# A change to a kernel

A Trainium2 kernel in raw Bass. Each change is traced through the code before it is run; then its result is given, and at the end why.

## The inputs

The reference program's inputs, by name, type and shape:

~~~text
L0_attn_x: float32 [2, 512, 256]
L0_attn_qkv_w: float32 [3072, 256]
L0_attn_qkv_b: float32 [3072]
L0_attn_out_w: float32 [256, 2048]
L0_attn_out_b: float32 [256]
L0_attn_sinks: float32 [32]
L0_ffn_ln1_w: float32 [256]
L0_ffn_wq: float32 [256, 2048]
L0_ffn_wk: float32 [256, 512]
L0_ffn_wv: float32 [256, 512]
L0_ffn_wo: float32 [2048, 256]
L0_ffn_ln2_w: float32 [256]
L0_ffn_gate_w: float32 [256, 8]
L0_ffn_w1: float32 [8, 256, 1024]
L0_ffn_w2: float32 [8, 1024, 256]
L0_ffn_w3: float32 [8, 256, 1024]
L0_c: float32 [2, 256]
L0_wmod: float32 [256, 1536]
~~~

## The kernel

This version passes the check below. Parts that the changes do not touch are left out, as marked.

~~~python
from contextlib import ExitStack
import concourse.bass as bass
from concourse import mybir
F32 = mybir.dt.float32
F32R = mybir.dt.float32r
U32 = mybir.dt.uint32
I32 = mybir.dt.int32
ALU = mybir.AluOpType
ACT = mybir.ActivationFunctionType
P = 128
BATCH, SEQ, D = 2, 512, 256
NT = BATCH * SEQ // P
TB = SEQ // P
KC = D // P
HD = 64
NKV, QM = 8, 4
HQ = QM * HD
QKV = HQ + 2 * HD
NE, FF = 8, 1024
NF = FF // P
# ... lines 21 to 27 stand in the diff
NMOD = 6 * D
class Layer:
    def __init__(self, window, unit_base, kt_base, by_vector):
        self.window = window
        self.by_vector = by_vector
        self.unit_base, self.kt_base = unit_base, kt_base
        self.keys = [min(t + 1, 2) if window else t + 1 for t in range(TB)]
        self.kt_round = sum(self.keys) * BATCH
    def ntiles(self, s):
# ... lines 37 to 45 left out
        before = sum(self.keys[i % TB] for i in range(s % NT)) + s // NT * self.kt_round
# ... lines 47 to 51 left out
def exists(g, s):
    return not isinstance(g, int) or 0 <= NT * g + s < NT * NKV
def wait(eng, sem, value):
    if not isinstance(value, int) or value > 0:
        eng.wait_ge(sem, value)
def rounds(eng, step):
    for s in range(-2, NT):
        step(0, s)
    with eng.Fori(1, NKV - 1) as g:
# ... lines 61 to 64 left out
def build(nc, x, w_attn, wo_attn, b_attn, outb, sinks, w_ffn, wo_ffn, ln1, ln2, gate, w_moe,
          cT, wmod, rope_cos, rope_sin, mask_win, mask_causal, ident, expert_ids, before, xg, yg, out):
# ... lines 67 to 69 left out
    with ctx:
        def sb(name, shape, dt=F32):
            return ctx.enter_context(nc.sbuf_tensor(name, shape, dt))
# ... lines 73 to 75 left out
        def sem(name):
            return ctx.enter_context(nc.semaphore(name))
        N_CONST = 12
        idn = sb("idn", [P, P])
        sink_b = sb("sink_b", [P, NKV * QM])
        outb_b = sb("outb_b", [P, D])
        ln1_b = sb("ln1_b", [P, D])
        ln2_b = sb("ln2_b", [P, D])
        ids = sb("ids", [P, NE])
        modb = sb("modb", [P, BATCH, NMOD])
        xN = sb("xN", [P, NT, D])
        uN = sb("uN", [P, NT, D])
        yN = sb("yN", [P, NT, D])
        hb = sb("hb", [P, 2, D])
        hTh = sb("hTh", [P, KC, NT * P], F32R)
        hTl = sb("hTl", [P, KC, NT * P], F32R)
        pick = sb("pick", [33, P], F32R)
        t1 = sb("t1", [P, QM + 1, HD])
        mrawV = sb("mrawV", [P, EV])
        biasraw = mrawV[0:33, 0:NKV * QKV]
# ... lines 96 to 120 left out
        woraw = sb_att("woraw", [P, 2 * D])
# ... lines 122 to 129 left out
        woh = sb_att("woh", [P, 2 * 2 * D], F32R)
        wol = sb_att("wol", [P, 2 * 2 * D], F32R)
        bufA = sb_att("bufA", [P, EW], F32R)
        bufB = sb_att("bufB", [P, EW], F32R)
# ... lines 134 to 166 left out
        slotf = sb("slotf", [P, NT, NE])
        chosen = sb("chosen", [P, 2, NT, NE])
        slotr = sb("slotr", [P, 2 * NT])
        slots = sb("slots", [P, 2 * NT], U32)
        slots_out = sb("slots_out", [P, 2 * NT], U32)
        order = sb("order", [P, 2, NT])
        share = sb("share", [P, 2, NT])
        bound = sb("bound", [P, NT])
        above = sb("above", [P, NE, NT])
        ntil = sb("ntil", [P, NE])
        base = sb("base", [P, NE + 1])
# ... lines 178 to 192 stand in the diff
        psX = [bank("psX0"), bank("psX1")]
        psO = bank("psO")
# ... lines 195 to 208 stand in the diff
        st_zero = sem("st_zero")
        st_xg = sem("st_xg")
        st_y = sem("st_y")
        st_out = sem("st_out")
        v_seq = sem("v_seq")
        a_sq = sem("a_sq")
        v_u = sem("v_u")
        a_bias = sem("a_bias")
        a_yi = sem("a_yi")
# ... lines 218 to 260 left out
        s_X = sem("s_X")
        a_ph = sem("a_ph")
        v_pl = sem("v_pl")
        s_PV = sem("s_PV")
        a_oh = sem("a_oh")
        v_ol = sem("v_ol")
        s_Y = sem("s_Y")
        v_y = sem("v_y")
        s_rt = sem("s_rt")
# ... lines 270 to 279 stand in the diff
        m_up = sem("m_up")
# ... lines 281 to 307 stand in the diff
        def _(sp):
            sp.dma_start(cS[:, :], cT).then_inc(ld_c, 16)
            sp.dma_start(wmod_s, wmod).then_inc(ld_c, 16)
            sp.dma_start(xN[:, :, :], x.rearrange("b (t p) d -> p (b t) d", p=P)).then_inc(ld_x, 16)
            sp.dma_start(wraw[:, :], w_attn[0]).then_inc(ld_w, 16)
            sp.dma_start(woraw[:, :], wo_attn[0]).then_inc(ld_wo, 16)
            for dst, src in ((idn, ident), (mwin, mask_win), (mcau, mask_causal)):
                sp.dma_start(dst[:, :], src).then_inc(ld_k, 16)
            for dst, src in ((cosw, rope_cos), (sinw, rope_sin), (graw, gate)):
                sp.dma_start(dst[:, :, :], src).then_inc(ld_k, 16)
            for dst, src in ((sink_b, sinks), (outb_b, outb), (ln1_b, ln1), (ln2_b, ln2), (ids, expert_ids)):
                sp.dma_start(dst[:, :], src.partition_broadcast(P)).then_inc(ld_k, 16)
            sp.dma_start(biasraw, b_attn.partition_broadcast(33)).then_inc(ld_k, 16)
            for n, (w_d, wo_d) in enumerate(((w_attn, wo_attn), (w_ffn, wo_ffn))):
                def load_round(g):
                    done = 3 * (NKV * n + g)
                    wait(sp, g_w, done)
                    sp.dma_start(wraw[:, :], w_d[bass.ds(g, 1)].rearrange("o p n -> (o p) n")).then_inc(ld_w, 16)
                    sp.dma_start(woraw[:, :], wo_d[bass.ds(g, 1)].rearrange("o p n -> (o p) n")).then_inc(ld_wo, 16)
                if n > 0:
                    load_round(0)
                else:
                    sp.wait_ge(g_zero, 1)
                    for rows, signal in ((xg, st_zero), (yg, st_y)):
                        sp.dma_start(rows.rearrange("(t p) d -> p t d", p=P),
                                     uN[:, 0:1, :].broadcast_to([P, MAXT + 2, D])).then_inc(signal, 16)
# ... lines 334 to 352 stand in the diff
                sp.dma_start(out[t // TB, t % TB * P:(t % TB + 1) * P, :], xN[:, t, :]).then_inc(st_out, 16)
            sp.wait_ge(st_out, 16 * NT)
        @block.gpsimd
        def _(pool):
            G = nc.gpsimd
            GA, GB = modb[:, :, 2 * D:3 * D], modb[:, :, 5 * D:6 * D]
            gsign = cB[:, :, :].rearrange("p n q -> p (n q)").rearrange("p (b d) -> p b d", b=BATCH)
            done = [0]
            def link(ins):
                done[0] += 1
                ins.then_inc(g_seq, 1)
                pool.wait_ge(g_seq, done[0])
            def gate_rows(m):
                link(G.tensor_scalar(gsign, m, 0.0, 2.0, ALU.is_ge, ALU.mult))
                link(G.tensor_scalar(gsign, gsign, 1.0, None, ALU.subtract))
                link(G.tensor_tensor(m, m, gsign, ALU.mult))
                link(G.tensor_scalar(m, m, 0.25, None, ALU.max))
                link(G.tensor_tensor(m, m, gsign, ALU.mult))
            G.memset(uN[:, 0, :], 0.0).then_inc(g_zero, 1)
            G.memset(bufB[:, 0:2 * NT * 3 * HD].bitcast(F32), 0.0).then_inc(p_init, 1)
            for L in (LA, LB):
                n = 0 if L is LA else 1
                def split_piece(g, piece, L=L, n=n):
                    r = NKV * n + g
                    if piece < 2:
                        wait(pool, ld_w, 16 * (r + 1))
                        wait(pool, s_proj, L.unit(g - 2, NT - 1))
                        at = parity(g) * (KC * QKV) + piece * QKV
                        hi, lo, raw = wh[:, bass.ds(at, QKV)], wl[:, bass.ds(at, QKV)], wraw[:, piece * QKV:(piece + 1) * QKV]
                    else:
                        wait(pool, ld_wo, 16 * (r + 1))
                        wait(pool, s_Y, L.unit(g - 2, NT - 1))
                        at = parity(g) * 2 * D
                        hi, lo, raw = woh[:, bass.ds(at, 2 * D)], wol[:, bass.ds(at, 2 * D)], woraw[:, :]
                    apart(pool)
                    nc.gpsimd.tensor_copy(hi, raw).then_inc(g_hi, 1)
                    wait(pool, g_hi, 3 * r + piece + 1)
                    apart(pool)
                    nc.gpsimd.tensor_tensor(lo, raw, hi, ALU.subtract).then_inc(g_w, 1)
                def step(g, s, L=L):
                    if L is LA and exists(g, s):
                        wait(pool, v_max, L.head(g, s, QM - 1))
                        wait(pool, a_es, L.unit(g, s - 4))
                        apart(pool)
                        nc.gpsimd.tensor_tensor(esin[:, s % 4, :], sink_b[:, bass.ds(g * QM, QM)],
                                                nmax[:, s % 4, :], ALU.add).then_inc(g_es, 1)
                    if L is LA and exists(g, s + 2):
                        wait(pool, v_rope, L.unit(g, s + 2))
                        wait(pool, qk_lo, L.unit(g, s + 1))
                        nc.gpsimd.tensor_tensor(qk[:, :, :], t1[:, :, :], t2[:, :, :], ALU.add).then_inc(g_add, 1)
                        wait(pool, g_add, L.unit(g, s + 2))
                        wait(pool, s_tk, L.unit(g, s))
                        k2 = qk[:, QM, :].unsqueeze(1).broadcast_to([P, 2, HD])
                        apart(pool)
# ... lines 407 to 409 left out
                        nc.gpsimd.tensor_tensor(qn[:, s % 2, :, 1, :], qk[:, 0:QM, :], qn[:, s % 2, :, 0, :],
                                                ALU.subtract)
                        nc.gpsimd.tensor_tensor(kn[:, s % 2, 1, :, :], k2, kn[:, s % 2, 0, :, :],
                                                ALU.subtract).then_inc(qk_lo, 1)
                    if s in (0, 1, 2) and exists(g, NT):
                        split_piece(g + 1, s)
                for piece in range(3):
                    split_piece(0, piece)
                pool.wait_ge(v_mod, 2 * BATCH if L is LA else 3 * BATCH)
                pool.wait_ge(s_mod, 3 * BATCH)
                gate_rows(GA if L is LA else GB)
                rounds(pool, step)
                if L is LA:
                    for t in range(NT):
# ... lines 424 to 440 stand in the diff
                for i in range(2):
# ... lines 442 to 454 stand in the diff
                    nc.gpsimd.indirect_dma_start(dst[:, t, :], None, yg[:, :],
                                                 bass.IndirectOffsetOnAxis(ap=slots_out[:, n:n + 1], axis=0))\
                      .then_inc(ld_g[i][t], 16)
        @block.tensor
        def _(pe):
            mm = nc.tensor.matmul
            pe.wait_ge(v_cb, KC * BATCH)
            pe.wait_ge(ld_c, 32)
            for n in range(BATCH * 3):
                c, b = n // BATCH, n % BATCH
                wait(pe, v_mod, n - 1)
                for k in range(KC):
                    last = mm(psS[n % 2][:, :], cB[:, k * BATCH + b, :], wmod_s[:, k, c * 512:(c + 1) * 512],
                              start=(k == 0), stop=(k == KC - 1))
                last.then_inc(s_mod, 1)
            def to_features(phase, behind=None):
                for t in range(NT):
# ... lines 472 to 475 left out
                    src = hAll[:, t, :] if phase == 2 else hb[:, t % 2, :]
                    wait(pe, v_htl, n + 1 - 2)
                    for k in range(KC):
                        last = nc.tensor.transpose(psX[t % 2][:, k * P:(k + 1) * P], src[:, k * P:(k + 1) * P],
                                                   idn[:, :])
# ... lines 481 to 483 left out
            def attention(L, phase):
                def scores(g, s, j):
# ... lines 486 to 491 left out
                    for c in range(2):
                        last = mm(psS[j % 2][:, 0:n], qT[:, s % NT, j * P:(j + 1) * P], kT[:, c, k0:k0 + n],
                                  start=(c == 0), stop=(c == 1))
                    last.then_inc(s_S, 1)
                def turn_probs(g, s, k):
# ... lines 497 to 501 left out
                    for j in range(QM):
                        last = nc.tensor.transpose(psX[slot][:, j * P:(j + 1) * P],
                                                   probs[:, s % 4, j, k * P:(k + 1) * P], idn[:, :])
                    last.then_inc(s_X, 1)
                def values(g, s, k):
# ... lines 507 to 514 left out
                    for v, pT in ((0, pTh), (1, pTh), (0, pTl)):
                        for r in range(2):
                            lhsT = vpad[:, v, kv, HD:3 * HD] if r == 0 else vpad[:, v, kv, 0:2 * HD]
                            last = mm(psO[:, 0:2 * P], lhsT, pairs(pT)[:, r],
# ... lines 519 to 521 left out
                def project(g, s):
# ... lines 523 to 527 left out
                    if isinstance(g, int) and g == 0 and 0 <= s < NT:
                        pe.wait_ge(v_htl, NT * phase + s + 1)
                    at = parity(g + s // NT) * (KC * QKV)
                    t = s % NT
                    n = 0
                    for k in range(KC):
                        for a, w in ((hTh, wh), (hTl, wh), (hTh, wl)):
                            n += 1
                            last = mm(psP[:, 0:QKV], a[:, k, t * P:(t + 1) * P], w[:, bass.ds(at + k * QKV, QKV)],
                                      start=(n == 1), stop=(n == 3 * KC and L is LB))
                    if L is LA:
                        last = mm(psP[:, 0:QKV], pick[:, :], bias[:, bass.ds((g + s // NT) * QKV, QKV)],
                                  start=False, stop=True)
                    last.then_inc(s_proj, 1)
                def turn_q(g, s):
                    wait(pe, qk_lo, L.unit(g, s))
                    wait(pe, v_tk, L.unit(g, s - 1))
                    for j in range(QM):
                        last = nc.tensor.transpose(psT[:, j * P:(j + 1) * P],
                                                   qn[:, s % 2, j, :, :].rearrange("p c d -> p (c d)").bitcast(F32),
                                                   idn[:, :])
                    last.then_inc(s_tq, 1)
                def turn_k(g, s):
                    wait(pe, a_tq, L.unit(g, s))
                    for c in range(2):
                        kk = kn[:, s % 2, c, :, :].rearrange("p r d -> p (r d)").bitcast(F32)
                        last = nc.tensor.transpose(psT[:, c * P:(c + 1) * P], kk, idn[:, :])
                    last.then_inc(s_tk, 1)
                def out_project(g, s):
# ... lines 557 to 562 left out
                    at = parity(g2) * 2 * D
                    n = 0
                    for i in range(2):
                        for a, w in ((oh, woh), (ol, woh), (oh, wol)):
                            n += 1
                            last = mm(psY[:, 0:D], a[:, s % 2, i * P:(i + 1) * P], w[:, bass.ds(at + i * D, D)],
# ... lines 569 to 637 left out
            def logits(t):
# ... lines 639 to 642 left out
                for k in range(KC):
                    for a in (hTh, hTl):
                        n += 1
                        last = mm(psY[:, t * 2 * NE:(t + 1) * 2 * NE], a[:, k, t * P:(t + 1) * P], gw[:, k, :],
                                  start=(t == 0 and n == 1), stop=(n == 2 * KC), skip_group_check=True)
                last.then_inc(s_rt, 1)
            to_features(2, logits)
            logits(NT - 2)
            logits(NT - 1)
            pe.wait_ge(v_pick, 1)
            pe.wait_ge(ld_before, 16)
            picks = picked[:, :, :].rearrange("p t e -> p (t e)")
            mm(psO[:, 0:NT * NE], before_s[:, :], picks, start=True, stop=True)
# ... lines 656 to 709 stand in the diff
            act.wait_ge(ld_c, 32)
            nc.scalar.activation(cE[:, :], cS[:, :], ACT.Exp, scale=-1.0).then_inc(a_ec, 1)
            def roots(n):
                act.wait_ge(v_var, n + 1)
                nc.scalar.activation(sd[:, :], vare[:, :], ACT.Sqrt).then_inc(a_root, 1)
            def features_hi(phase):
                for t in range(NT):
                    n = NT * phase + t
                    act.wait_ge(s_ht, n + 1)
                    copy(hTh[:, :, t * P:(t + 1) * P], psX[t % 2][:, 0:D].rearrange("p (k n) -> p k n", k=KC))\
                        .then_inc(a_hth, 1)
            def attention(L):
# ... lines 722 to 741 left out
                def probs_hi(g, s, k):
# ... lines 743 to 745 left out
                    copy(pTh[:, slot, :], psX[slot][:, :]).then_inc(a_ph, 1)
                def out_hi(g, s):
                    wait(act, s_PV, L.kt_all(g, s))
                    wait(act, s_Y, L.unit(g, s - 2))
                    copy(oh[:, s % 2, :], psO[:, 0:2 * P]).then_inc(a_oh, 1)
                def project_hi(g, s):
                    wait(act, s_proj, L.unit(g, s))
                    if L is LB:
                        wait(act, s_tk, L.unit(g, s - 2))
                        copy(qn[:, s % 2, :, 0, :], psP[:, 0:HQ].rearrange("p (h d) -> p h d", d=HD))
                        copy(kn[:, s % 2, 0, :, :], psP[:, HQ:HQ + HD].unsqueeze(1).broadcast_to([P, 2, HD]))\
# ... lines 757 to 760 left out
                    copy(vpad[:, 0, s % NT, HD:2 * HD], psP[:, HQ + HD:QKV]).then_inc(a_vh, 1)
                def write_qT(g, s):
                    wait(act, s_tq, L.unit(g, s))
                    wait(act, s_S, L.head(g - 1, s, QM - 1))
                    copy(qT[:, s % NT, :], psT[:, :]).then_inc(a_tq, 1)
# ... lines 766 to 824 left out
            copy(bias[:, :], biasraw).then_inc(a_bias, 1)
            copy(yN[:, :, :], outb_b[:, :].unsqueeze(1).broadcast_to([P, NT, D])).then_inc(a_yi, 1)
            def squares(ready):
                for t in range(NT):
                    act.wait_ge(*ready(t))
# ... lines 830 to 832 left out
            attention(LA)
            roots(1)
            squares(lambda t: (v_u, t + 1))
            roots(2)
            features_hi(1)
            attention(LB)
            squares(lambda t: (v_y, LB.unit(NKV - 1, t)))
            roots(3)
# ... lines 841 to 888 stand in the diff
        def _(dve):
            V = nc.vector
            reached = {}
            def link(ins, signal=v_seq):
                reached[signal.name] = reached.get(signal.name, 0) + 1
                ins.then_inc(signal, 1)
                dve.wait_ge(signal, reached[signal.name])
            def layer_norm(src, n):
# ... lines 897 to 904 left out
                link(V.tensor_scalar(vare[:, :], mv[:, :, 1], EPS, None, ALU.add), v_var)
# ... lines 906 to 910 left out
            link(V.tensor_scalar(cD[:, :], cE[:, :], 1.0, None, ALU.add))
            link(V.reciprocal(cR[:, :], cD[:, :]))
            link(V.tensor_tensor(cD[:, :], cS[:, :], cR[:, :], ALU.mult))
            for n in range(KC * BATCH):
                link(V.tensor_scalar(cB[:, n, :], ones[:, :], cD[:, n:n + 1], None, ALU.mult), v_cb)
            def modulation_rows(n):
                c, b = n // BATCH, n % BATCH
                dve.wait_ge(s_mod, n + 1)
                V.tensor_copy(modb[:, b, c * 512:(c + 1) * 512], psS[n % 2][:, :]).then_inc(v_mod, 1)
# ... lines 920 to 927 left out
            link(V.tensor_tensor(bias[32:33, :], biasraw[32:33, :], bias[32:33, :], ALU.subtract))
            SA, CA, GA, SB, CB, GB = (modb[:, :, i * D:(i + 1) * D] for i in range(6))
            dve.wait_ge(v_mod, 4)
            link(V.tensor_scalar(CA, CA, 1.0, None, ALU.add))
            def first_features(t):
# ... lines 933 to 935 left out
                if t == BATCH:
                    dve.wait_ge(v_mod, 6)
                    link(V.tensor_scalar(CB, CB, 1.0, None, ALU.add))
                    link(V.tensor_copy(gw[:, :, 0:NE], graw[:, :, :]))
                    link(V.tensor_tensor(gw[:, :, NE:2 * NE], graw[:, :, :], gw[:, :, 0:NE], ALU.subtract), v_gate)
# ... lines 941 to 943 left out
            def mean_square(n):
                dve.wait_ge(a_sq, NT * (n + 1))
                link(V.tensor_scalar(vare[:, :], ssq[:, :], 1.0 / D, EPS, ALU.mult, ALU.add), v_var)
            def modulate(dst, src, t, c, s):
                b = t // TB
                link(V.scalar_tensor_tensor(dst, src[:, t, :], mv[:, t, 0:1], c[:, b, :], ALU.subtract, ALU.mult))
                return V.scalar_tensor_tensor(dst, dst, rs[:, t:t + 1], s[:, b, :], ALU.mult, ALU.add)
            def features_lo(phase, t):
                n = NT * phase + t
                dve.wait_ge(a_hth, n + 1)
                V.tensor_tensor(hTl[:, :, t * P:(t + 1) * P], psX[t % 2][:, 0:D].rearrange("p (k n) -> p k n", k=KC),
                                hTh[:, :, t * P:(t + 1) * P], ALU.subtract).then_inc(v_htl, 1)
# ... lines 956 to 963 left out
            def attention(L):
                def mask_max(g, s, j):
# ... lines 966 to 969 left out
                    apart(dve)
                    mask = mwin[:, 2 * P - n:] if L is LA else mcau[:, SEQ - n:]
                    V.tensor_tensor_reduce(probs[:, s % 4, j, 0:n], psS[j % 2][:, 0:n], mask, -SCALE, 3e38,
                                           ALU.add, ALU.min, nmax[:, s % 4, j:j + 1]).then_inc(v_max, 1)
                def normalise(g, s):
                    wait(dve, a_exp, L.head(g, s, QM - 1))
                    d = sums
                    if L is LA:
                        wait(dve, a_es, L.unit(g, s))
                        V.tensor_tensor(den[:, s % 4, :], sums[:, s % 4, :], esink[:, s % 4, :], ALU.add).then_inc(v_den, 1)
# ... lines 980 to 984 left out
                    for j in range(L.by_vector):
                        pj = probs[:, s % 4, j, 0:n]
                        last = V.tensor_scalar(pj, pj, rden[:, s % 4, j:j + 1], None, ALU.mult)
                    last.then_inc(v_norm, 1)
                def probs_lo(g, s, k):
                    slot = L.kt_slot(s, k)
                    wait(dve, a_ph, L.kt(g, s, k))
                    V.tensor_tensor(pTl[:, slot, :], psX[slot][:, :], pTh[:, slot, :], ALU.subtract).then_inc(v_pl, 1)
                def out_lo(g, s):
                    wait(dve, a_oh, L.unit(g, s))
                    V.tensor_tensor(ol[:, s % 2, :], psO[:, 0:2 * P], oh[:, s % 2, :], ALU.subtract).then_inc(v_ol, 1)
                def rotate(g, s):
                    wait(dve, s_proj, L.unit(g, s))
                    qkp = psP[:, 0:HQ + HD]
# ... lines 999 to 1001 left out
                    V.tensor_tensor(t1[:, :, :], heads, cosw[:, t, :].unsqueeze(1).broadcast_to([P, QM + 1, HD]),
                                    ALU.mult)
# ... lines 1004 to 1006 left out
                    for r in range(2):
                        last = V.tensor_tensor(t2h[:, :, r, :], halves[:, :, 1 - r, :],
                                               sinr[:, r, :].unsqueeze(1).broadcast_to([P, QM + 1, HD // 2]), ALU.mult)
                    last.then_inc(v_rope, 1)
                def project_lo(g, s):
                    wait(dve, a_vh, L.unit(g, s))
                    if L is LB:
                        V.tensor_tensor(qn[:, s % 2, :, 1, :], psP[:, 0:HQ].rearrange("p (h d) -> p h d", d=HD),
                                        qn[:, s % 2, :, 0, :], ALU.subtract)
                        V.tensor_tensor(kn[:, s % 2, 1, :, :], psP[:, HQ:HQ + HD].unsqueeze(1).broadcast_to([P, 2, HD]),
                                        kn[:, s % 2, 0, :, :], ALU.subtract).then_inc(qk_lo, 1)
                    V.tensor_tensor(vpad[:, 1, s % NT, HD:2 * HD], psP[:, HQ + HD:QKV], vpad[:, 0, s % NT, HD:2 * HD],
                                    ALU.subtract).then_inc(v_vl, 1)
                def write_kT(g, s):
                    wait(dve, s_tk, L.unit(g, s))
                    wait(dve, s_S, L.head(g - 1, s % NT // TB * TB + TB - 1 + s // NT * NT, QM - 1))
                    V.tensor_copy(kT[:, :, s % NT * P:(s % NT + 1) * P], psT[:, 0:2 * P].rearrange("p (c n) -> p c n", c=2))\
                     .then_inc(v_tk, 1)
                def add_y(g, s):
# ... lines 1026 to 1028 left out
                    V.tensor_tensor(yt, psY[:, 0:D], yt, ALU.add).then_inc(v_y, 1)
# ... lines 1030 to 1098 left out
            features(1, lambda t: V.scalar_tensor_tensor(hb[:, t % 2, :], yN[:, t, :], rs[:, t:t + 1], ln1_b[:, :],
                                                         ALU.mult, ALU.mult).then_inc(v_h, 1))
# ... lines 1101 to 1103 left out
            features(2, lambda t: V.scalar_tensor_tensor(hAll[:, t, :], yN[:, t, :], rs[:, t:t + 1], ln2_b[:, :],
                                                         ALU.mult, ALU.mult).then_inc(v_h, 1))
            dve.wait_ge(s_rt, NT)
            parts = psY[:, 0:NT * 2 * NE].rearrange("p (t c e) -> p t c e", c=2, e=NE)
            link(V.tensor_copy(logit[:, :, :], parts[:, :, 0, :]))
            link(V.tensor_tensor(logit[:, :, :], logit[:, :, :], parts[:, :, 1, :], ALU.add))
            link(V.tensor_reduce(lmax[:, :], logit[:, :, :], mybir.AxisListType.X, ALU.max))
            link(V.tensor_tensor(logit[:, :, :], logit[:, :, :], lmax[:, :].unsqueeze(2).broadcast_to([P, NT, NE]),
                                 ALU.subtract), v_lmax)
            dve.wait_ge(a_rt, 1)
            link(V.tensor_reduce(prs[:, :], pr[:, :, :], mybir.AxisListType.X, ALU.add))
            link(V.reciprocal(prr[:, :], prs[:, :]))
            link(V.tensor_tensor(pr[:, :, :], pr[:, :, :], prr[:, :].unsqueeze(2).broadcast_to([P, NT, NE]), ALU.mult))
# ... lines 1117 to 1122 left out
            link(V.tensor_copy(topf[:, :, :], topi[:, :, :]))
            link(V.tensor_tensor(tops[:, :], top[:, :, 0], top[:, :, 1], ALU.add))
            link(V.reciprocal(topr[:, :], tops[:, :]))
            link(V.tensor_tensor(topw[:, :, :], top[:, :, 0:2], topr[:, :].unsqueeze(2).broadcast_to([P, NT, 2]), ALU.mult))
            idb = ids[:, :].unsqueeze(1).broadcast_to([P, NT, NE])
            for i, c in ((0, c0), (1, c1)):
                link(V.tensor_tensor(c[:, :, :], idb, topf[:, :, i:i + 1].broadcast_to([P, NT, NE]), ALU.is_equal))
            link(V.tensor_tensor(picked[:, :, :], c0[:, :, :], c1[:, :, :], ALU.add), v_pick)
            link(V.memset(ahead[:, 0, :], 0.0))
# ... lines 1132 to 1138 stand in the diff
            for t in range(NT):
                link(V.tensor_tensor(ahead[:, t + 1, :], ahead[:, t, :], total[:, t, :], ALU.add))
            link(V.tensor_tensor(slotf[:, :, :], psO[:, 0:NT * NE].rearrange("p (t e) -> p t e", e=NE),
                                 ahead[:, 0:NT, :], ALU.add))
            link(V.tensor_tensor(above[:, :, :], ahead[:, NT, :].unsqueeze(2).broadcast_to([P, NE, NT]),
                                 bound[:, :].unsqueeze(1).broadcast_to([P, NE, NT]), ALU.is_gt))
            link(V.tensor_reduce(ntil[:, :], above[:, :, :], mybir.AxisListType.X, ALU.add))
# ... lines 1146 to 1152 stand in the diff
                link(V.tensor_reduce(slotr[:, i * NT:(i + 1) * NT], chosen[:, i, :, :], mybir.AxisListType.X, ALU.add))
            link(V.tensor_copy(slots[:, :], slotr[:, :]), v_slot)
# ... lines 1155 to 1161 stand in the diff
            for i in range(2):
# ... lines 1163 to 1200 stand in the diff
            for t in range(NT):
                b = t // TB
                dve.wait_ge(ld_g[1][t], 16)
                link(V.scalar_tensor_tensor(yN[:, t, :], second[:, t, :], share[:, 1, t:t + 1], yN[:, t, :], ALU.mult, ALU.add))
                link(V.tensor_tensor(yN[:, t, :], yN[:, t, :], GB[:, b, :], ALU.mult))
                V.tensor_tensor(xN[:, t, :], xN[:, t, :], yN[:, t, :], ALU.add).then_inc(v_out, 1)
def _tables():
    import math
    import numpy as np
# ... lines 1210 to 1226 left out
    before = np.where(j <= i, NEG, 0.0)
# ... lines 1228 to 1232 left out
def kernel(L0_attn_x, L0_attn_qkv_w, L0_attn_qkv_b, L0_attn_out_w, L0_attn_out_b, L0_attn_sinks,
# ... lines 1234 to 1243 left out
    def out_by_round(wo):
        return arr(wo).reshape(NKV, 2, P, D).transpose(0, 2, 1, 3).reshape(NKV, P, 2 * D)
# ... lines 1246 to 1250 left out
    w_moe = np.concatenate([by_rows(L0_ffn_w1), by_rows(L0_ffn_w3), by_rows(L0_ffn_w2)], 2)
    tables = _tables()
    ins = {
# ... lines 1254 to 1263 left out
        "gate": arr(L0_ffn_gate_w).reshape(KC, P, NE).transpose(1, 0, 2),
        "w_moe": w_moe,
# ... lines 1266 to 1275 left out
    for name in ("xg", "yg"):
        args.append(nc.dram_tensor(name, ((MAXT + 2) * P, D), F32, kind="Internal").ap())
    args.append(nc.dram_tensor("out_x", (BATCH, SEQ, D), F32, kind="ExternalOutput").ap())
# ... lines 1279 to 1281 left out
~~~

## The check

Each version is built for the chip and then run in the instruction-level simulator with its race detector on. The run must end, and the outputs must be finite and agree with the reference within bounds. A version can fail by a data race, a semaphore race, a deadlock, NaN or inf, wrong values, a read of memory that it has not written, or a refusal by the build. The simulator fills memory that was never written with NaN and refuses most reads of bytes that still belong to an earlier tile. The race detector takes semaphore waits and drains, with what follows from them, as order. Queue order serves between TensorE's matmuls and transposes, except in the row-tile case below; on another engine it does not order a compute instruction's write after an earlier compute instruction's read, whatever the distance. It also counts as data races, when nothing orders them, two engines on one PSUM bank and 32-partition quadrant, reads included; two matmuls from different row tiles of one tiling mode into one bank and quadrant; and two Pool instructions in which different Q7 cores both read or both write the same 16 partitions, the cores being counted from each operand's start partition. A wait on an engine's compute instruction covers its earlier compute instructions. Most reads of SBUF or PSUM bytes last written under another tensor's name are refused, padding included.

## Change 1, to the kernel above

~~~diff
--- before.py
+++ after.py
@@ -21,7 +21,12 @@
 EW = 2 * KC * FF + NF * D
 EV = EW // 2
 EP = EW // 4
-MAXT = 2 * NT + NE - 1
+TP = 320
+XT = -(-TP // P)
+MAXP = 2 * NT * P // TP + NE
+MAXT = ((MAXP + 1) * TP + XT * P + P - 1) // P - 2
+NPC = 8
+PC = EW // NPC
 SCALE = HD ** -0.5
 NEG = -1e30
 EPS = 1e-5
@@ -178,15 +183,22 @@
         base_i = sb("base_i", [P, NE + 1], I32)
         wgt_hi = [sb(f"wgt_hi{i}", [P, EW], F32R) for i in range(2)]
         wgt_lo = [sb(f"wgt_lo{i}", [P, EW], F32R) for i in range(2)]
-        mrawP = sb("mrawP", [P, 2, EP])
+        mrawB = sb("mrawB", [P, EV])
         hAll = sb("hAll", [P, NT, D])
         second = uN
-        xin = sb("xin", [P, D])
-        gTh, gTl = (a[:, 0, :].rearrange("p (h n) -> p h n", h=2) for a in (hTh, hTl))
-        xTh, xTl = (a[:, 1, 0:KC * P].rearrange("p (k n) -> p k n", k=KC) for a in (hTh, hTl))
-        relu_s = sb("relu_s", [P, 2, FF // 2])
-        gated = sb("gated", [P, 2, FF // 2])
-        ysb = sb("ysb", [P, D])
+        xin = sb("xin", [P, XT, D])
+        relu_s = sb("relu_s", [P, 2, TP])
+        gated = sb("gated", [P, 2, TP])
+        ysbT = sb("ysbT", [P, KC, TP])
+        ysb = modb[:, 0, 0:XT * D].rearrange("p (j d) -> p j d", d=D)
+        NR = 4
+        xTh, xTl = (a[:, :, :].rearrange("p k n -> p (k n)")[:, 0:KC * TP].rearrange("p (k n) -> p k n", k=KC)
+                    for a in (hTh, hTl))
+        gTh, gTl = (a[:, :, :].rearrange("p k n -> p (k n)")[:, KC * TP:(KC + NR) * TP].rearrange("p (r n) -> p r n", r=NR)
+                    for a in (hTh, hTl))
+        def raw_piece(q):
+            at = q % (NPC // 2) * PC
+            return (mrawV if q < NPC // 2 else mrawB)[:, at:at + PC]
         def bank(name):
             return ctx.enter_context(nc.psum_tensor(name, [P, 512], F32))
         psS = [bank("psS0"), bank("psS1")]
@@ -195,14 +207,13 @@
         psP = bank("psP")
         psT = bank("psT")
         psY = bank("psY")
-        psG = [psP, psT]
+        psU, psGt, psD, psTr = psS, psX, [psO, psP], [psT, psY]
         ld_c = sem("ld_c")
         ld_x = sem("ld_x")
         ld_k = sem("ld_k")
         ld_w = sem("ld_w")
         ld_wo = sem("ld_wo")
-        ld_v = sem("ld_v")
-        ld_p = [sem("ld_p0"), sem("ld_p1")]
+        ld_e = [sem(f"ld_e{q}") for q in range(NPC)]
         ld_xg = sem("ld_xg")
         ld_g = [[sem(f"ld_g{i}_{t}") for t in range(NT)] for i in range(2)]
         ld_before = sem("ld_before")
@@ -270,10 +281,8 @@
         v_pick = sem("v_pick")
         s_rank = sem("s_rank")
         v_slot = sem("v_slot")
-        w_vh = sem("w_vh")
-        w_vl = sem("w_vl")
-        w_ph = sem("w_ph")
-        w_pl = sem("w_pl")
+        w_hi = sem("w_hi")
+        w_lo = sem("w_lo")
         s_x = sem("s_x")
         a_x = sem("a_x")
         v_x = sem("v_x")
@@ -281,27 +290,25 @@
         m_gate = sem("m_gate")
         m_relu = sem("m_relu")
         m_g = sem("m_g")
-        s_g = sem("s_g")
         m_gh = sem("m_gh")
         m_gl = sem("m_gl")
         m_dn = sem("m_dn")
-        a_y = sem("a_y")
+        a_yd = sem("a_yd")
+        v_yd = sem("v_yd")
+        s_yt = sem("s_yt")
+        a_yo = sem("a_yo")
+        v_yo = sem("v_yo")
         block = ctx.enter_context(nc.Block())
         def apart(eng):
             eng.nop(nofuse=True)
-        def first_tile_of(eng, e):
-            return eng.value_load(base_i[0:1, bass.ds(e, 1)], min_val=0, max_val=MAXT)
-        def experts(eng, begin, tile):
-            def pair(m, more):
-                for buf in range(2):
-                    e = 2 * m + buf
-                    begin(e, buf, buf == 0 or more)
-                    if tile:
-                        with eng.Fori(first_tile_of(eng, e), first_tile_of(eng, e + 1)) as i:
-                            tile(i, buf)
-            with eng.Fori(0, NE // 2 - 1) as m:
-                pair(m, True)
-            pair(NE // 2 - 1, False)
+        def first_pass_of(eng, e):
+            return eng.value_load(base_i[0:1, bass.ds(e, 1)], min_val=0, max_val=MAXP)
+        def experts(eng, begin, one):
+            for e in range(NE):
+                first, end = first_pass_of(eng, e), first_pass_of(eng, e + 1)
+                begin(e, first)
+                with eng.Fori(first, end) as i:
+                    one(e, i)
         def parity(g):
             return g % 2
         @block.sync
@@ -334,19 +341,20 @@
                 with sp.Fori(1, NKV) as g:
                     load_round(g)
             def load_expert(e):
-                rows = w_moe[bass.ds(e, 1)].rearrange("o p n -> (o p) n")
-                wait(sp, w_vl, 2 * e)
-                sp.dma_start(mrawV[:, :], rows[:, 0:EV]).then_inc(ld_v, 16)
-                for j in range(2):
-                    if isinstance(e, int) and e == 0:
+                gone = 0 if e == 0 else NPC if e == 1 else NPC * first_pass_of(sp, e - 1) + NPC
+                for q in range(NPC):
+                    if e == 0 and q == NPC // 2:
                         sp.wait_ge(v_h, 2 * NT + 1)
-                    wait(sp, w_pl, 2 if isinstance(e, int) and e == 1 else 2 * e - 1 + j)
-                    sp.dma_start(mrawP[:, j, :], rows[:, EV + j * EP:EV + (j + 1) * EP]).then_inc(ld_p[j], 16)
+                    if e == 1:
+                        sp.wait_ge(w_lo, q + 1)
+                    elif e > 1:
+                        sp.wait_ge(w_lo, gone - NPC + q + 1)
+                    sp.dma_start(raw_piece(q), w_moe[e, :, q * PC:(q + 1) * PC]).then_inc(ld_e[q], 16)
             sp.wait_ge(v_gate, 1)
             load_expert(0)
             sp.dma_start(before_s[:, :], before).then_inc(ld_before, 16)
-            load_expert(1)
-            with sp.Fori(2, NE) as e:
+            sp.wait_ge(v_slot, 1)
+            for e in range(1, NE):
                 load_expert(e)
             for t in range(NT):
                 sp.wait_ge(v_out, t + 1)
@@ -424,17 +432,6 @@
                         pool.wait_ge(v_y, LA.unit(NKV - 1, t))
                         link(G.tensor_tensor(yN[:, t, :], yN[:, t, :], GA[:, t // TB, :], ALU.mult))
                         G.tensor_tensor(xN[:, t, :], xN[:, t, :], yN[:, t, :], ALU.add).then_inc(g_x, 1)
-            def split_expert(e, buf, used):
-                wait(pool, m_dn, used + 1)
-                for j in range(2):
-                    at = slice(EV + j * EP, EV + (j + 1) * EP)
-                    wait(pool, ld_p[j], 16 * (e + 1))
-                    apart(pool)
-                    nc.gpsimd.tensor_copy(wgt_hi[buf][:, at], mrawP[:, j, :]).then_inc(w_ph, 1)
-                    wait(pool, w_ph, 2 * e + j + 1)
-                    apart(pool)
-                    nc.gpsimd.tensor_tensor(wgt_lo[buf][:, at], mrawP[:, j, :], wgt_hi[buf][:, at], ALU.subtract)\
-                      .then_inc(w_pl, 1)
             pool.wait_ge(v_slot, 1)
             pool.wait_ge(st_zero, 16)
             for t in range(NT):
@@ -442,13 +439,9 @@
                     n = i * NT + t
                     nc.gpsimd.indirect_dma_start(xg[:, :], bass.IndirectOffsetOnAxis(ap=slots[:, n:n + 1], axis=0),
                                                  hAll[:, t, :], None).then_inc(st_xg, 16)
-            def begin(e, buf, more):
-                if more:
-                    split_expert(e + 1, 1 - buf, first_tile_of(pool, e))
-            experts(pool, begin, None)
             pool.wait_ge(v_slot, 2)
             for i, dst in ((0, hAll), (1, second)):
-                pool.wait_ge(st_y, 16 * first_tile_of(pool, NE - 1 + i) + 32)
+                pool.wait_ge(st_y, 32 * first_pass_of(pool, NE - 1 + i) + 48)
                 apart(pool)
                 for t in range(NT):
                     n = i * NT + t
@@ -656,54 +649,65 @@
             mm(psP[:, 0:NT * NE], ones[:, :], picks, start=True, stop=True).then_inc(s_rank, 1)
             def turn_tokens(i, signal=None):
                 wait(pe, ld_xg, 16 * (i + 1))
-                wait(pe, v_x, i)
+                wait(pe, a_yo, i)
+                wait(pe, v_yo, i)
                 for k in range(KC):
-                    last = nc.tensor.transpose(psY[:, k * P:(k + 1) * P], xin[:, k * P:(k + 1) * P], idn[:, :])
-                    if k == 0 and signal:
-                        last.then_inc(signal, 1)
+                    for j in range(XT):
+                        last = nc.tensor.transpose(psTr[k][:, j * P:(j + 1) * P], xin[:, j, k * P:(k + 1) * P], idn[:, :])
+                        if k == 0 and j == 0 and signal:
+                            last.then_inc(signal, 1)
                 last.then_inc(s_x, 1)
-            def tokens_times(buf, m, h, ps):
+            def hidden(e, m, f, ps):
+                hi, lo = wgt_hi[e % 2], wgt_lo[e % 2]
                 n = 0
                 for k in range(KC):
-                    at = (m * KC + k) * FF + h * 512
-                    for a, w in ((xTh, wgt_hi), (xTl, wgt_hi), (xTh, wgt_lo)):
+                    at = (m * KC + k) * FF + f * P
+                    for w, a in ((hi, xTh), (hi, xTl), (lo, xTh)):
                         n += 1
-                        last = mm(ps[:, :], a[:, k, :], w[buf][:, at:at + 512], start=(n == 1), stop=(n == 3 * KC))
+                        last = mm(ps[f % 2][:, 0:TP], w[:, at:at + P], a[:, k, :], start=(n == 1), stop=(n == 3 * KC))
                 return last
-            def turn_hidden(i, h):
-                wait(pe, m_g, 2 * i + h + 1)
-                for f in range(NF // 2):
-                    last = nc.tensor.transpose(psG[h][:, f * P:(f + 1) * P], gated[:, h, f * P:(f + 1) * P], idn[:, :])
-                last.then_inc(s_g, 1)
-            def down(buf, h, chunks):
-                for f in chunks:
-                    at = 2 * KC * FF + (h * NF // 2 + f) * D
-                    for n, (a, w) in enumerate(((gTh, wgt_hi), (gTl, wgt_hi), (gTh, wgt_lo))):
-                        last = mm(psO[:, 0:D], a[:, h, f * P:(f + 1) * P], w[buf][:, at:at + D],
-                                  start=(h == 0 and f == 0 and n == 0),
-                                  stop=(h == 1 and f == NF // 2 - 1 and n == 2))
+            def turn_output(i):
+                pe.wait_ge(a_yd, i + 1)
+                pe.wait_ge(v_yd, i + 1)
+                for j in range(XT):
+                    at = min(j * P, TP - P)
+                    for m in range(KC):
+                        last = nc.tensor.transpose(psTr[j // 2][:, (j % 2 * KC + m) * P:(j % 2 * KC + m + 1) * P],
+                                                   ysbT[:, m, at:at + P], idn[:, :])
+                last.then_inc(s_yt, 1)
+            def down(e, i, f):
+                pe.wait_ge(m_gl, NF * i + f + 1)
+                hi, lo = wgt_hi[e % 2], wgt_lo[e % 2]
+                for m in range(KC):
+                    at = 2 * KC * FF + f * D + m * P
+                    for n, (w, a) in enumerate(((hi, gTh), (hi, gTl), (lo, gTh))):
+                        last = mm(psD[m][:, 0:TP], w[:, at:at + P], a[:, f % NR, :],
+                                  start=(f == 0 and n == 0), stop=(f == NF - 1 and n == 2))
                 return last
-            def begin(e, buf, more):
-                wait(pe, w_vl, 2 * e + 2)
-                wait(pe, w_pl, 2 * e + 2)
+            def begin(e, first):
+                ready = NPC * first + NPC if e else NPC
+                pe.wait_ge(w_hi, ready)
+                pe.wait_ge(w_lo, ready)
                 apart(pe)
-            def tile(i, buf):
-                wait(pe, v_x, i + 1)
-                tokens_times(buf, 0, 0, psS[0]).then_inc(m_up, 1)
-                tokens_times(buf, 1, 0, psX[0]).then_inc(m_gate, 1)
-                tokens_times(buf, 0, 1, psS[1]).then_inc(m_up, 1)
-                turn_hidden(i, 0)
-                tokens_times(buf, 1, 1, psX[1]).then_inc(m_gate, 1)
-                wait(pe, m_gl, 2 * i + 1)
-                down(buf, 0, (0, 1))
-                turn_hidden(i, 1)
+            def one(e, i):
+                pe.wait_ge(v_x, i + 1)
+                for f in range(NF):
+                    if f > 1:
+                        pe.wait_ge(m_relu, NF * i + f - 1)
+                    hidden(e, 0, f, psU).then_inc(m_up, 1)
+                    if f > 1:
+                        pe.wait_ge(m_g, NF * i + f - 1)
+                    hidden(e, 1, f, psGt).then_inc(m_gate, 1)
+                    if f == 0:
+                        turn_output(i)
+                    else:
+                        down(e, i, f - 1)
                 turn_tokens(i + 1)
-                down(buf, 0, (2, 3))
-                wait(pe, m_gl, 2 * i + 2)
-                down(buf, 1, range(4)).then_inc(m_dn, 1)
+                down(e, i, NF - 1).then_inc(m_dn, 1)
             pe.wait_ge(v_slot, 1)
             turn_tokens(0, m_dn)
-            experts(pe, begin, tile)
+            experts(pe, begin, one)
+            turn_output(first_pass_of(pe, NE))
         @block.scalar
         def _(act):
             copy = lambda o, i: nc.scalar.activation(o, i, ACT.Copy)
@@ -841,48 +845,55 @@
             features_hi(2)
             act.wait_ge(v_lmax, 1)
             nc.scalar.activation(pr[:, :, :], logit[:, :, :], ACT.Exp).then_inc(a_rt, 1)
-            def split_hi(e, buf):
-                wait(act, ld_v, 16 * (e + 1))
-                for j in range(2):
-                    at = slice(j * EP, (j + 1) * EP)
-                    copy(wgt_hi[buf][:, at], mrawV[:, at]).then_inc(w_vh, 1)
+            def split_hi(e, q):
+                act.wait_ge(ld_e[q], 16 * (e + 1))
+                copy(wgt_hi[e % 2][:, q * PC:(q + 1) * PC], raw_piece(q)).then_inc(w_hi, 1)
             def load_tokens(i):
-                act.dma_start(xin[:, :], xg[bass.ds(i * P, P), :]).then_inc(ld_xg, 16)
+                act.dma_start(xin[:, :, :], xg[bass.ds(i * TP, XT * P), :].rearrange("(j p) d -> p j d", p=P))\
+                   .then_inc(ld_xg, 16)
             def tokens_hi(i):
-                wait(act, s_x, i + 1)
+                act.wait_ge(s_x, i + 1)
                 load_tokens(i + 1)
-                copy(xTh[:, :, :], psY[:, 0:D].rearrange("p (k n) -> p k n", k=KC)).then_inc(a_x, 1)
-            def begin(e, buf, more):
-                if more:
-                    split_hi(e + 1, 1 - buf)
+                for k in range(KC):
+                    last = copy(xTh[:, k, :], psTr[k][:, 0:TP])
+                last.then_inc(a_x, 1)
             def output(i):
-                wait(act, m_dn, i + 1)
-                wait(act, st_y, 16 * i + 16)
-                copy(ysb[:, :], psO[:, 0:D]).then_inc(a_y, 1)
-                wait(act, a_y, i + 1)
-                act.dma_start(yg[bass.ds(i * P, P), :], ysb[:, :]).then_inc(st_y, 16)
-            def tile(i, buf):
+                act.wait_ge(m_dn, i + 1)
+                copy(ysbT[:, 0, :], psD[0][:, 0:TP]).then_inc(a_yd, 1)
+            def store(i):
+                act.wait_ge(s_yt, i + 1)
+                act.wait_ge(st_y, 32 * i + 16)
+                copy(ysb[:, 0:2, :], psTr[0][:, :].rearrange("p (j d) -> p j d", d=D)).then_inc(a_yo, 1)
+                act.wait_ge(a_yo, i + 1)
+                act.dma_start(yg[bass.ds(i * TP, 2 * P), :].rearrange("(j p) d -> p j d", p=P), ysb[:, 0:2, :])\
+                   .then_inc(st_y, 16)
+                act.wait_ge(v_yo, i + 1)
+                act.dma_start(yg[bass.ds(i * TP + 2 * P, TP - 2 * P), :], ysb[XT * P - TP:P, 2, :]).then_inc(st_y, 16)
+            def begin(e, first):
+                apart(act)
+            def one(e, i):
                 output(i)
-                for h in range(2):
-                    wait(act, m_up, 2 * i + h + 1)
-                    nc.scalar.activation(relu_s[:, h, :], psS[h][:, :], ACT.Relu).then_inc(m_relu, 1)
-                    if h == 0:
-                        hidden_hi(i, 0)
-                hidden_hi(i, 1)
+                for f in range(NF):
+                    act.wait_ge(m_up, NF * i + f + 1)
+                    if f > 1:
+                        act.wait_ge(m_g, NF * i + f - 1)
+                    nc.scalar.activation(relu_s[:, f % 2, :], psU[f % 2][:, 0:TP], ACT.Relu).then_inc(m_relu, 1)
+                    act.wait_ge(m_g, NF * i + f + 1)
+                    copy(gTh[:, f % NR, :], gated[:, f % 2, :]).then_inc(m_gh, 1)
+                    if f == 0:
+                        store(i)
+                    if e + 1 < NE:
+                        split_hi(e + 1, f)
                 tokens_hi(i + 1)
-            def hidden_hi(i, h):
-                wait(act, s_g, 2 * i + h + 1)
-                copy(gTh[:, h, :], psG[h][:, :]).then_inc(m_gh, 1)
-            split_hi(0, 0)
-            for j in range(2):
-                act.wait_ge(ld_p[j], 16)
-                copy(wgt_hi[0][:, EV + j * EP:EV + (j + 1) * EP], mrawP[:, j, :]).then_inc(w_ph, 1)
+            for q in range(NPC):
+                split_hi(0, q)
             act.wait_ge(st_xg, 16 * 2 * NT)
             load_tokens(0)
             tokens_hi(0)
-            experts(act, begin, tile)
-            tiles = first_tile_of(act, NE)
+            experts(act, begin, one)
+            tiles = first_pass_of(act, NE)
             output(tiles)
+            store(tiles)
             act.wait_ge(ld_xg, 16 * (tiles + 2))
             apart(act)
         @block.vector
@@ -1132,7 +1143,7 @@
             link(V.memset(base[:, 0:1], 0.0))
             link(V.memset(bound[:, 0:1], -1.0))
             for k in range(1, NT):
-                last = V.memset(bound[:, k:k + 1], float(k * P))
+                last = V.memset(bound[:, k:k + 1], float(k * TP))
             link(last)
             dve.wait_ge(s_rank, 1)
             link(V.tensor_copy(total[:, :, :], psP[:, 0:NT * NE].rearrange("p (t e) -> p t e", e=NE)))
@@ -1146,7 +1157,7 @@
             for e in range(NE):
                 link(V.tensor_tensor(base[:, e + 1:e + 2], base[:, e:e + 1], ntil[:, e:e + 1], ALU.add))
             link(V.tensor_copy(base_i[:, :], base[:, :]))
-            link(V.scalar_tensor_tensor(slotf[:, :, :], base[:, 0:NE].unsqueeze(1).broadcast_to([P, NT, NE]), float(P),
+            link(V.scalar_tensor_tensor(slotf[:, :, :], base[:, 0:NE].unsqueeze(1).broadcast_to([P, NT, NE]), float(TP),
                                         slotf[:, :, :], ALU.mult, ALU.add))
             for i, c in ((0, c0), (1, c1)):
                 link(V.tensor_tensor(chosen[:, i, :, :], slotf[:, :, :], c[:, :, :], ALU.mult))
@@ -1155,7 +1166,7 @@
             s0, s1 = slotr[:, 0:NT], slotr[:, NT:2 * NT]
             link(V.tensor_tensor(order[:, 0, :], s0, s1, ALU.min))
             link(V.tensor_tensor(order[:, 1, :], s0, s1, ALU.max))
-            link(V.tensor_scalar(slots_out[:, :], order[:, :, :].rearrange("p i t -> p (i t)"), float(P), None, ALU.add),
+            link(V.tensor_scalar(slots_out[:, :], order[:, :, :].rearrange("p i t -> p (i t)"), float(TP), None, ALU.add),
                  v_slot)
             link(V.tensor_tensor(order[:, 0, :], s0, s1, ALU.is_lt))
             link(V.tensor_tensor(order[:, 1, :], s0, s1, ALU.is_gt))
@@ -1163,38 +1174,44 @@
                 link(V.tensor_tensor(share[:, i, :], topw[:, :, 0], order[:, i, :], ALU.mult))
                 link(V.tensor_tensor(slotr[:, 0:NT], topw[:, :, 1], order[:, 1 - i, :], ALU.mult))
                 link(V.tensor_tensor(share[:, i, :], share[:, i, :], slotr[:, 0:NT], ALU.add))
-            def split_lo(e, buf):
-                for j in range(2):
-                    at = slice(j * EP, (j + 1) * EP)
-                    wait(dve, w_vh, 2 * e + j + 1)
-                    V.tensor_tensor(wgt_lo[buf][:, at], mrawV[:, at], wgt_hi[buf][:, at], ALU.subtract).then_inc(w_vl, 1)
+            def split_lo(e, q, done):
+                at = slice(q * PC, (q + 1) * PC)
+                dve.wait_ge(w_hi, done + q + 1)
+                V.tensor_tensor(wgt_lo[e % 2][:, at], raw_piece(q), wgt_hi[e % 2][:, at], ALU.subtract).then_inc(w_lo, 1)
             def tokens_lo(i):
-                wait(dve, a_x, i + 1)
-                V.tensor_tensor(xTl[:, :, :], psY[:, 0:D].rearrange("p (k n) -> p k n", k=KC), xTh[:, :, :],
-                                ALU.subtract).then_inc(v_x, 1)
-            def begin(e, buf, more):
-                if more:
-                    split_lo(e + 1, 1 - buf)
-            def tile(i, buf):
-                def gate(h):
-                    wait(dve, m_gate, 2 * i + h + 1)
-                    wait(dve, m_relu, 2 * i + h + 1)
-                    V.tensor_tensor(gated[:, h, :], psX[h][:, :], relu_s[:, h, :], ALU.mult).then_inc(m_g, 1)
-                def hidden_lo(h):
-                    wait(dve, m_gh, 2 * i + h + 1)
-                    V.tensor_tensor(gTl[:, h, :], psG[h][:, :], gTh[:, h, :], ALU.subtract).then_inc(m_gl, 1)
-                gate(0)
-                hidden_lo(0)
-                gate(1)
-                hidden_lo(1)
+                dve.wait_ge(a_x, i + 1)
+                for k in range(KC):
+                    last = V.tensor_tensor(xTl[:, k, :], psTr[k][:, 0:TP], xTh[:, k, :], ALU.subtract)
+                last.then_inc(v_x, 1)
+            def output(i):
+                dve.wait_ge(m_dn, i + 1)
+                V.tensor_copy(ysbT[:, 1, :], psD[1][:, 0:TP]).then_inc(v_yd, 1)
+            def store(i):
+                dve.wait_ge(s_yt, i + 1)
+                dve.wait_ge(st_y, 32 * i + 16)
+                V.tensor_copy(ysb[:, 2, :], psTr[1][:, 0:D]).then_inc(v_yo, 1)
+            def begin(e, first):
+                apart(dve)
+            def one(e, i):
+                output(i)
+                for f in range(NF):
+                    dve.wait_ge(m_gate, NF * i + f + 1)
+                    dve.wait_ge(m_relu, NF * i + f + 1)
+                    V.tensor_tensor(gated[:, f % 2, :], psGt[f % 2][:, 0:TP], relu_s[:, f % 2, :], ALU.mult).then_inc(m_g, 1)
+                    dve.wait_ge(m_gh, NF * i + f + 1)
+                    V.tensor_tensor(gTl[:, f % NR, :], gated[:, f % 2, :], gTh[:, f % NR, :], ALU.subtract).then_inc(m_gl, 1)
+                    if f == 0:
+                        store(i)
+                    if e + 1 < NE:
+                        split_lo(e + 1, f, NPC * i + NPC)
                 tokens_lo(i + 1)
-            split_lo(0, 0)
-            for j in range(2):
-                at = slice(EV + j * EP, EV + (j + 1) * EP)
-                dve.wait_ge(w_ph, j + 1)
-                V.tensor_tensor(wgt_lo[0][:, at], mrawP[:, j, :], wgt_hi[0][:, at], ALU.subtract).then_inc(w_pl, 1)
+            for q in range(NPC):
+                split_lo(0, q, 0)
             tokens_lo(0)
-            experts(dve, begin, tile)
+            experts(dve, begin, one)
+            tiles = first_pass_of(dve, NE)
+            output(tiles)
+            store(tiles)
             for t in range(NT):
                 dve.wait_ge(ld_g[0][t], 16)
                 link(V.scalar_tensor_tensor(yN[:, t, :], hAll[:, t, :], share[:, 0, t:t + 1], yN[:, t, :], ALU.mult, ALU.add))
~~~

### Trace

**Step 1. Hunks in order.**
- Constants: TP=320, XT=3, MAXP=2048//320+8=14, MAXT=(15·320+384+127)//128−2=39, NPC=8, PC=6144/8=768.
- Buffers: `mrawP` becomes `mrawB`, xin grows to three tiles, relu_s and gated shrink, `ysbT` is new, and `ysb` is a view of `modb`. xTh and gTh are re-cut from hTh.
- PSUM: psU=psS, psGt=psX, psD=[psO, psP], psTr=[psT, psY].
- Semaphores: ld_e[8], w_hi, w_lo, a_yd, v_yd, s_yt, a_yo and v_yo arrive; nine others go.
- `experts` is unrolled over e, with one Fori of passes each.
- SP loads eight pieces per expert. Pool loses its splitting and its st_y counts change.
- PE computes hidden features transposed, then down, then turns the output. ACT and DVE follow.
- Routing: bounds, slots and slots_out scale by TP.

**Step 2. Space and views.** mrawB (EV=3072) equals 2·EP. The rest changes by +2048 −1536 −1536 −1024 +2560 = +512 bytes per partition; the total cannot be formed because allocations are left out. hTh holds 2048 columns; xTh takes 0:640 and gTh 640:1920, which fits. `ysb` is modb[:, 0, 0:768], batch 0's SA, CA and GA; GB starts at 1280. GA's last read is on Pool before the scatters, and the first ysb write lies behind s_yt, itself behind ld_xg and `act.wait_ge(st_xg, 16 * 2 * NT)`. That is ordered.

**Step 3. Rows.** bound[0]=−1 gives each expert at least one pass, and at most 14 in all. The last load is load_tokens(tiles+1): 15·320+384=5184 rows, within 41·128=5248. Store i writes rows 320i to 320i+319. For j=2, `at = min(256, 192)` = 192, so partitions 64:128 hold tokens 256..319, matching `ysb[XT * P - TP:P, 2, :]`, 64 rows. slots_out adds 320, so pass p is stored by store(p+1). Indices agree.

**Step 4. Weight counts.** split_lo(0) gives w_lo=8. Pass i then gives 8+8i+f+1, until expert 7, which splits nothing. SP for e=2 waits 8·first(1)+q+1, reached in the last pass of expert 0, when piece q of expert 1 is consumed. PE waits 8·first+8 for expert e, the total after all earlier passes. Could wgt[(e+1)%2] be overwritten while expert e−1 reads it? ACT and DVE split only after store(i), whose `s_yt` wait follows expert e−1's matmuls in PE order. A second pass re-splits the same values; ACT's m_g wait covers DVE's earlier reads. Clean.

**Step 5. Pass pipeline.** Slot f%4 of gTh: m_gate f+1 follows down(f−2) on PE, so down(f−4) is finished. psU and psGt wait on m_relu and m_g for f>1; for f=0,1 of the next pass, down(7) waited for m_gl of f=7, which covers both engines. relu_s waits m_g f−1. gated is reread only before DVE's m_gh wait. xTh is rewritten after s_x(i+2), behind all hidden matmuls of pass i.

**Step 6. psT and psY.** turn_output(i) follows v_x ≥ i+1, and v_x follows a_x. turn_tokens(i+1) waits a_yo and v_yo ≥ i+1. The final turn_output has no v_x wait, but a_yd and v_yd at tiles+1 come after tokens_hi(tiles) and tokens_lo(tiles) on their engines. ACT reads psT while DVE reads psY in store: different banks. turn_output fills psT columns 0:512 and psY 0:256, exactly what store reads.

**Step 7. st_y.** Zeroing gives 16, and each store gives 32. Store(i+1) issues after 32(i+1)+16, both DMAs of store i. The shared semaphore is therefore read only at full counts, as the Trainium skill's DMA page asks. Pool's 32·base+48 means store(base) is finished. For i=1 that is base[8]=tiles, the last store.

**Step 8. Progress.** First trip: turn_tokens(0) sets m_dn=1, so output(0) runs before any down. PE f=0: hidden, hidden, turn_output(0) needing a_yd=1 and v_yd=1, both given by output(0). ACT store(0) needs s_yt=1 and v_yo=1; DVE reaches its store after gTl of f=0. SP load_expert(1) needs only v_slot and w_lo. Last trip: m_dn ends at 1+tiles, which releases output(tiles). No cycle.

**Step 9. What does output(0) read?** It is triggered by the transpose's m_dn, not by a down. ACT runs `copy(ysbT[:, 0, :], psD[0][:, 0:TP])`, which is psO[:, 0:320]; DVE reads psP[:, 0:320]. Writers of psP before that: project writes `psP[:, 0:QKV]`, QKV=256+128=384, so 320 columns are covered. Writers of psO: `mm(psO[:, 0:2 * P], ...)`, columns 0:256, and `mm(psO[:, 0:NT * NE], ...)`, columns 0:64. The old copy read `psO[:, 0:D]`, also 256 columns, so it stayed inside written data. Columns 256:320 have no printed writer before output(0); the first down, which writes 0:320, comes at f=1 of pass 0, after turn_output(0) has waited for a_yd. An earlier write in left-out lines is possible but not shown, and the changed lines add none.

**Step 10. Consequence.** These 64 columns are bytes never written. The copy takes them into ysbT[:, 0, 256:320], PE turns them, and store(0) puts them in yg rows 256..319. No slots_out is below 320, so the gathers never fetch them and the outputs would stay finite. The check, however, refuses a read of unwritten memory itself, and the NaN fill also appears on the way. The order is fixed by semaphores, so it occurs on every schedule.

**Step 11. Weighing.** The counts, rings and banks close. The one open place is output(0) reading psO columns 256:320 before any printed write, met on the first trip. The forecast is a read of never-written PSUM; NaN on the way is the second reading of the same event. A pass would need an unseen wider write of psO.

Verdict before the run: it reads memory that it has not written, or goes out of bounds (chance of passing: 20 in 100).

### Result

The version read memory that it had not written, or went out of bounds.

~~~text
RuntimeError: Attempt to read data for psum tensor psO (id: 5) accessed memory that's partially uninitialized
~~~

## Trying a fix

Step 9 found it: the message's psO is `psD[0]`, and its partially uninitialized part is columns 256:320, which `output(0)` reads through TP. They need written data first; a DVE memset between `s_rank` and `v_slot` finds the bank idle and precedes `m_dn`.

~~~diff
--- before.py
+++ after.py
@@ -1147,4 +1147,5 @@
             link(last)
             dve.wait_ge(s_rank, 1)
+            link(V.memset(psO[:, 2 * P:TP], 0.0))
             link(V.tensor_copy(total[:, :, :], psP[:, 0:NT * NE].rearrange("p (t e) -> p t e", e=NE)))
             for t in range(NT):
~~~

All 320 columns now hold finite data before `output(0)`. PE finishes its routing matmuls before `s_rank` and waits for `v_slot` before raising `m_dn`, so the memset meets no other user of the bank; `link` keeps its own count. The first down overwrites the zeros with `start`. No buffer or other semaphore total changes. The remaining risk is a later fault that the early stop hid in the pass pipeline or the stores, whose counts and orders appear to close. Chance of passing: 82 in 100.

The patched version passed the check.

The run confirms that `psO` was the only unwritten read the check still met, and that the later passes and stores hold in the simulator; the patched version was not run on a chip. The memset removes the unwritten read, since the copy now reads zeros that DVE wrote; it quiets the check without changing any row of `yg` that the outputs use. It gives up no part of the change, at the cost of one DVE instruction with its wait. ACT could write the columns behind `st_xg`, with a wait before its copy.

## Why change 1 failed

The deciding rule comes from the check: a copy out of PSUM may read only bytes that the kernel has written, even where the values are thrown away. A count vouches only for the instruction that raises it and for what is ordered before that; here a transpose raises the first `m_dn` ahead of every `down`, so it vouches for no product of `down`. Before the change the copy took only `psO[:, 0:D]`, which `mm(psO[:, 0:2 * P], ...)` had written. By the code only the checker objects, since the gathers skip these rows.

The trace in hindsight. The forecast was right. Steps 9 and 10 decide it, and both hold: the widths compared in the one and the rows never gathered in the other.

One sentence of step 5 is false, without bearing on the verdict. `gated` is reread after DVE's `m_gh` wait too, by the subtract into `gTl`. The slot is still safe: `down` for f waits `m_gl`, and the `m_gate` count that releases the slot's next write, at f+2, follows that `down` on PE.

Step 9 left open a wider earlier write to `psO` in left-out lines; the result settles that none covered the columns. Step 2 could not form the space total, and the run settles that the build accepted it. The failing run stopped before it could test all of steps 4 to 8; the patched version keeps those lines and passes. The trace named no second fault, and none showed.

To carry over. When a read grows wider and its first run is released by a dummy signal instead of a real product, compare the bytes that it reads with those that earlier instructions wrote.
